# A change to a kernel

A Trainium2 kernel in raw Bass. Each change is traced through the code before it is run; then its result is given, and at the end why.

## The reference

~~~python
import numpy as np
import jax
import jax.numpy as jnp
def _softmax(x, axis=-1):
    return jax.nn.softmax(x, axis=axis)
def _gelu(x):
    return jax.nn.gelu(x, approximate=True)
def _silu(x):
    return jax.nn.silu(x)
def _sigmoid(x):
    return jax.nn.sigmoid(x)
def _layernorm(x, axis=-1, eps=1e-05):
    m = jnp.mean(x, axis=axis, keepdims=True)
    v = jnp.var(x, axis=axis, keepdims=True)
    return (x - m) / jnp.sqrt(v + eps)
def _scatter_add(tgt, idx, src, axis=0):
    return tgt.at[idx].add(src)
def _segment_sum(src, seg, n):
    return jax.ops.segment_sum(src, seg, n)
kernel_name = 'mk_prb_d1_jaxref_r4_553093'
def setup_inputs(seed: int=0):
    np.random.seed(seed)
    _w = jnp.asarray
    def _L0_attn_setup():
        import jax, jax.numpy as jnp
        import numpy as np
        B, N, D_IN, D_OUT, H = (2, 512, 256, 256, 16)
        HEAD_DIM = D_OUT // H
        key = jax.random.key(seed)
        ks = jax.random.split(key, 8)
        s = 0.02
        return {'x': jax.random.normal(ks[0], (B, N, D_IN), dtype=jnp.float32), 'Wq': jax.random.normal(ks[1], (D_IN, D_OUT), dtype=jnp.float32) * s, 'Wk': jax.random.normal(ks[2], (D_IN, D_OUT), dtype=jnp.float32) * s, 'Wv': jax.random.normal(ks[3], (D_IN, D_OUT), dtype=jnp.float32) * s, 'Wo': jax.random.normal(ks[4], (D_OUT, D_OUT), dtype=jnp.float32) * s, 'bo': jnp.zeros((D_OUT,), dtype=jnp.float32), 'w': jax.random.uniform(ks[5], (H,), dtype=jnp.float32), 'v': jax.random.uniform(ks[6], (H,), dtype=jnp.float32)}
    _L0_attn_in = _L0_attn_setup()
    def _L0_ffn_setup():
        import jax, jax.numpy as jnp
        import numpy as np
        E = 8
        TOPK = 2
        SCALE = 2.0
        key = jax.random.key(seed)
        ks = jax.random.split(key, 12)
        B, S, D, F, R = (2, 128, 256, 1024, 16)
        w = lambda k, shp: jax.random.normal(k, shp, dtype=jnp.float32) * 0.02
        return {'hidden_states': jax.random.normal(ks[0], (B, S, D), dtype=jnp.float32), 'gate_w': w(ks[1], (E, D)), 'w_gate': w(ks[2], (F, D)), 'w_up': w(ks[3], (F, D)), 'w_down': w(ks[4], (D, F)), 'A1': w(ks[5], (E, R, D)), 'B1': w(ks[6], (E, F, R)), 'A3': w(ks[7], (E, R, D)), 'B3': w(ks[8], (E, F, R)), 'A2': w(ks[9], (E, R, F)), 'B2': w(ks[10], (E, D, R))}
    _L0_ffn_in = _L0_ffn_setup()
    _d = {'L0_attn_x': _L0_attn_in['x'], 'L0_attn_Wq': _L0_attn_in['Wq'], 'L0_attn_Wk': _L0_attn_in['Wk'], 'L0_attn_Wv': _L0_attn_in['Wv'], 'L0_attn_Wo': _L0_attn_in['Wo'], 'L0_attn_bo': _L0_attn_in['bo'], 'L0_attn_w': _L0_attn_in['w'], 'L0_attn_v': _L0_attn_in['v'], 'L0_ffn_gate_w': _L0_ffn_in['gate_w'], 'L0_ffn_w_gate': _L0_ffn_in['w_gate'], 'L0_ffn_w_up': _L0_ffn_in['w_up'], 'L0_ffn_w_down': _L0_ffn_in['w_down'], 'L0_ffn_A1': _L0_ffn_in['A1'], 'L0_ffn_B1': _L0_ffn_in['B1'], 'L0_ffn_A3': _L0_ffn_in['A3'], 'L0_ffn_B3': _L0_ffn_in['B3'], 'L0_ffn_A2': _L0_ffn_in['A2'], 'L0_ffn_B2': _L0_ffn_in['B2']}
    _x0 = _d['L0_attn_x']
    _d['L0_attn_x'] = jax.random.normal(jax.random.fold_in(jax.random.key(seed), 1), (4, 2048, 256), dtype=_x0.dtype)
    del _x0
    return _d
def reference(L0_attn_x, L0_attn_Wq, L0_attn_Wk, L0_attn_Wv, L0_attn_Wo, L0_attn_bo, L0_attn_w, L0_attn_v, L0_ffn_gate_w, L0_ffn_w_gate, L0_ffn_w_up, L0_ffn_w_down, L0_ffn_A1, L0_ffn_B1, L0_ffn_A3, L0_ffn_B3, L0_ffn_A2, L0_ffn_B2):
    def _L0_attn_ref(x, Wq, Wk, Wv, Wo, bo, w, v):
        import jax, jax.numpy as jnp
        import numpy as np
        B, N, D_IN, D_OUT, H = (2, 512, 256, 256, 16)
        HEAD_DIM = D_OUT // H
        b, n, _ = x.shape
        h = w.shape[0]
        hd = Wq.shape[1] // h
        def proj(W):
            return (x @ W).reshape(b, n, h, hd).transpose(0, 2, 1, 3)
        q, k, val = (proj(Wq), proj(Wk), proj(Wv))
        pos = jnp.arange(n)
        R = jnp.abs(pos[:, None] - pos[None, :]).astype(x.dtype)
        wv = w[:, None, None]
        vv = v[:, None, None]
        R_hat = (1.0 + jnp.exp(vv)) / (1.0 + jnp.exp(vv - wv * R))
        scores = jax.nn.relu(jnp.einsum('bhqd,bhkd->bhqk', q, k)) * R_hat[None]
        causal = jnp.triu(jnp.ones((n, n), dtype=bool), k=1)
        scores = jnp.where(causal[None, None], -jnp.inf, scores)
        attn = jax.nn.softmax(scores / np.sqrt(hd).astype(x.dtype), axis=-1)
        ctx = jnp.einsum('bhqk,bhkd->bhqd', attn, val)
        ctx = ctx.transpose(0, 2, 1, 3).reshape(b, n, h * hd)
        return ctx @ Wo + bo
    def _L0_ffn_ref(hidden_states, gate_w, w_gate, w_up, w_down, A1, B1, A3, B3, A2, B2):
        import jax, jax.numpy as jnp
        import numpy as np
        E = 8
        TOPK = 2
        SCALE = 2.0
        B, S, D = hidden_states.shape
        x = hidden_states.reshape(-1, D)
        N = x.shape[0]
        probs = jax.nn.softmax(x @ gate_w.T, axis=-1)
        vals, idx = jax.lax.top_k(probs, TOPK)
        rw = vals / jnp.sum(vals, axis=-1, keepdims=True)
        weight = jnp.zeros((N, E), x.dtype).at[jnp.arange(N)[:, None], idx].add(rw)
        common_w1 = x @ w_gate.T
        common_w3 = x @ w_up.T
        d1 = jnp.einsum('enr,efr->enf', jnp.einsum('nd,erd->enr', x, A1), B1) * SCALE
        d3 = jnp.einsum('enr,efr->enf', jnp.einsum('nd,erd->enr', x, A3), B3) * SCALE
        act = jax.nn.silu(common_w1[None] + d1) * (common_w3[None] + d3)
        out = jnp.einsum('ne,enf->nf', weight, act) @ w_down.T
        z = jnp.einsum('enf,erf->enr', act, A2)
        out = out + jnp.einsum('ne,enr,edr->nd', weight, z, B2) * SCALE
        return out.reshape(B, S, D)
    x = L0_attn_x
    xn = _layernorm(x, axis=-1)
    x = x + _L0_attn_ref(xn, L0_attn_Wq, L0_attn_Wk, L0_attn_Wv, L0_attn_Wo, L0_attn_bo, L0_attn_w, L0_attn_v) + _L0_ffn_ref(xn, L0_ffn_gate_w, L0_ffn_w_gate, L0_ffn_w_up, L0_ffn_w_down, L0_ffn_A1, L0_ffn_B1, L0_ffn_A3, L0_ffn_B3, L0_ffn_A2, L0_ffn_B2)
    return x
_drawn_inputs = setup_inputs
def setup_inputs(seed=0):
    import zlib
    import numpy as np
    out = dict(_drawn_inputs(seed))
    spreads = {'L0_attn_bo': (0.0, 2.0)}
    factors = {'L0_attn_Wq': 8.0,
     'L0_attn_Wk': 8.0,
     'L0_attn_Wv': 8.0,
     'L0_attn_Wo': 8.0,
     'L0_attn_w': 8.0,
     'L0_attn_v': 8.0,
     'L0_ffn_gate_w': 8.0,
     'L0_ffn_A1': 8.0,
     'L0_ffn_B1': 8.0,
     'L0_ffn_A3': 8.0,
     'L0_ffn_B3': 8.0,
     'L0_ffn_A2': 8.0,
     'L0_ffn_B2': 8.0}
    for name, (base, spread) in spreads.items():
        noise = np.random.default_rng([zlib.crc32(name.encode()), seed]).standard_normal(out[name].shape)
        drawn = base * np.exp(spread * noise) if base else spread * noise
        out[name] = jnp.asarray(drawn.astype(out[name].dtype))
    for name, factor in factors.items():
        out[name] = (out[name] * factor).astype(out[name].dtype)
    return out
~~~

## The kernel

This version passes the check below. Parts that the changes do not touch are left out, as marked.

~~~python
import concourse.bass as bass
from concourse import mybir
from contextlib import ExitStack
F32 = mybir.dt.float32
BF16 = mybir.dt.bfloat16
U32 = mybir.dt.uint32
ALU = mybir.AluOpType
ACT = mybir.ActivationFunctionType
P = 128
B, N, D = 4, 2048, 256
H, HD = 16, 16
F, E, R = 1024, 8, 16
ER = E * R
EPS = 1e-5
LORA_SCALE = 2.0
DT = D // P
FT = F // P
G = 512
GT = G // P
GB = N // G
TT = B * N // P
NP = 3
QK_STORES = 2 * DT * NP
PIECES = ["xT0", "xT1", "v0", "v1", "v2", "v3", "u0", "u1", "q0", "q1", "mask0", "mask1", "weight0", "weight1", "k0", "k1"]
NPC = len(PIECES)
JOBS = [(0, 0)] + [job for f in range(1, FT) for job in ((f, 0), (f - 1, 1))] + [(FT - 1, 1)]
NJ = len(JOBS)
JOB_AT = {job: n for n, job in enumerate(JOBS)}
PIECES_AFTER = {1: (0, 1)} | {n: (n,) for n in range(2, NJ)}
NG1 = B * GB
TABLE = P - 1 + N
ROWS = 8 * HD
class UnitLoads:
    def __init__(self, u, qx, kx, factor, v_ctx, q_parts, k_parts, table, v_dram, qk_in, factor_in, v_in):
        b, h = u // H, u % H
        self.qx, self.kx, self.factor, self.v_ctx = qx, kx, factor, v_ctx
        self.q = q_parts[h, :, :, b * N:(b + 1) * N].rearrange("a d t -> (a d) t")
        self.k = k_parts[h, :, :, b * N:(b + 1) * N]
        self.table_row = bass.AP(tensor=table.tensor, offset=h * TABLE, ap=[[1, P], [1, N]])
        self.v_rows = v_dram[b].rearrange("(t p) d -> p t d", p=P)
        self.qk_in, self.factor_in, self.v_in = qk_in, factor_in, v_in
    def load_qk(self, sp):
        sp.dma_start(self.qx[0:2 * NP * HD, :], self.q.unsqueeze(0).to_broadcast([2, NP * HD, N])).then_inc(self.qk_in, 16)
        sp.dma_start(self.qx[2 * NP * HD:ROWS, :], self.q[0:2 * HD, :]).then_inc(self.qk_in, 16)
        for a, (r0, r1) in enumerate(((0, 3), (3, 6), (6, 8))):
            sp.dma_start(self.kx[r0 * HD:r1 * HD, :], self.k[a:a + 1].to_broadcast([r1 - r0, HD, N])).then_inc(self.qk_in, 16)
    def load_factor(self, sp):
        sp.dma_start(self.factor[:], self.table_row).then_inc(self.factor_in, 16)
    def load_v(self, sp):
        sp.dma_start(self.v_ctx[:], self.v_rows).then_inc(self.v_in, 16)
def ffn_and_projections(nc, x, wq, wk, wv_router, bo, w, v, a13, wg, wu, b1, b3, wd, a2, b2, q_parts, k_parts, v_dram, y_dram, table, ident, early, unit0):
    ctx = ExitStack()
    with ctx:
        def sb(name, shape, dt=F32):
            return ctx.enter_context(nc.sbuf_tensor(name, shape, dt))
        def sem(name):
            return ctx.enter_context(nc.semaphore(name))
# ... lines 58 to 92 left out
        DC = N // P
# ... lines 94 to 97 left out
        ps = ctx.enter_context(nc.psum_tensor("ps", [P, 8, G], F32))
# ... lines 99 to 113 left out
        WEIGHT_LOADS = 7
# ... lines 115 to 117 left out
        def all_groups(engine, prepare, work):
            prepare(0, 0)
            with engine.Fori(0, NG1 // 2 - 1) as pair:
                for i in range(2):
                    work(2 * pair + i, i, True, True)
            work(NG1 - 2, 0, True, False)
            work(NG1 - 1, 1, False, False)
        @block.sync
        def _(sp):
            def load_x(g):
                sp.dma_start(x_sb, x_rows[bass.ds(g, 1)].rearrange("a p t d -> (a p) t d")).then_inc(x_in, 16)
            def store_prepared(g, i):
                for m in range(2 * DT):
                    sp.wait_ge(parts_done, g * (2 * DT) + m + 1)
                    dst = q_parts if m < DT else k_parts
                    heads = slice((m % DT) * H // DT, (m % DT + 1) * H // DT)
                    for a in range(NP):
                        sp.dma_start(dst[heads, a, :, bass.ds(g * G, G)], parts[:, m, a, :]).then_inc(qk_stored, 16)
                sp.wait_ge(piece_out, g * NPC + NPC)
                sp.dma_start(v_rows[bass.ds(g, 1)].rearrange("a p t d -> (a p) t d"), v_sb).then_inc(v_stored, 16)
            def prepare(g, i):
                sp.wait_ge(x_used, 1)
                load_x(1)
                store_prepared(g, i)
            def work(g, i, prepares, loads):
# ... lines 143 to 145 left out
                if prepares:
                    store_prepared(g + 1, 1 - i)
                else:
                    sp.wait_ge(x_used, NG1)
                    sp.wait_ge(piece_psum, (NG1 - 1) * NPC + 2)
# ... lines 151 to 191 left out
            def work(g, i, prepares, loads):
                for n, (f, s) in enumerate(JOBS):
                    pool.wait_ge(act_done, g * NJ + NJ + n - 2)
                    pool.wait_ge(silu_done, g * NJ + n + 1)
                    nc.gpsimd.tensor_tensor(silu_w[:, n % 3, :], silu[:, n % 3, :], weightT[i][:, s, :], ALU.mult).then_inc(silu_w_done, 1)
                    if s == 1 and f >= 1:
                        sum_slots(g, f - 1)
                sum_slots(g, FT - 1)
            def sum_slots(g, f):
                pool.wait_ge(act_done, g * NJ + NJ + JOB_AT[f, 1] + 1)
                pool.wait_ge(y_done, g * 2 + 2)
                nc.gpsimd.tensor_tensor(both[:, f, :], act[:, 0, f, :], act[:, 1, f, :], ALU.add).then_inc(both_done, 1)
            def prepare(g, i):
                pool.wait_ge(table_stored, 32)
            all_groups(pool, prepare, work)
        @block.scalar
        def _(act_e):
# ... lines 209 to 214 left out
            def std_dev(g):
                act_e.wait_ge(stats_done, g + 1)
                nc.scalar.activation(std[:], mean_var[:, :, 1], ACT.Sqrt, bias=eps_col[:]).then_inc(std_done, 1)
            def piece(g, i, k):
                name = PIECES[k]
                what, t = name[:-1], int(name[-1]) if name[-1].isdigit() else 0
                bank = ps[:, 6 + k % 2, :]
                if name == "q0":
# ... lines 223 to 226 left out
                if what in ("q", "k"):
                    m = t + (DT if what == "k" else 0)
                    if m >= 2:
                        act_e.wait_ge(rest_done, g * (2 * DT) + m - 1)
# ... lines 231 to 241 left out
                elif what == "weight":
                    last = copy(weightT[i][:, t, :], bank)
                else:
                    copy(logits[:, t, :], bank[:, D:D + E])
                    last = copy(v_sb[:, t, :], bank[:, 0:D])
                last.then_inc(piece_out, 1)
            def prepare(g, i):
                std_dev(g)
                for k in range(NPC):
                    piece(g, i, k)
            def work(g, i, prepares, loads):
                if prepares:
                    std_dev(g + 1)
                for n, (f, s) in enumerate(JOBS):
                    act_e.wait_ge(silu_w_done, g * NJ + NJ + n - 2)
                    act_e.wait_ge(h_psum, g * NJ + n + 1)
                    nc.scalar.activation(silu[:, n % 3, :], ps[:, 2 * (f % 3), :], ACT.Silu).then_inc(silu_done, 1)
                    for k in PIECES_AFTER.get(n, ()) if prepares else ():
                        piece(g + 1, 1 - i, k)
            all_groups(act_e, prepare, work)
        @block.vector
        def _(dve):
# ... lines 264 to 284 left out
            def decay_factors():
                dve.wait_ge(decay_exp, 2)
                nc.vector.tensor_scalar(factors, factors, 1.0, None, ALU.add).then_inc(decay_step, 1)
                dve.wait_ge(decay_step, 1)
                nc.vector.reciprocal(factors, factors).then_inc(decay_step, 1)
                dve.wait_ge(decay_step, 2)
                nc.vector.scalar_tensor_tensor(out=factors, in0=ev1.unsqueeze(2).to_broadcast([P, H, DC]), scalar=1.0, in1=factors, op0=ALU.add, op1=ALU.mult).then_inc(decay_step, 1)
            def start_y(g, i):
                dve.wait_ge(y_stored, g * 16 + 16)
                nc.vector.tensor_tensor(y_sb[i][:], x_sb, bo_sb[:].unsqueeze(1).to_broadcast([P, GT, D]), ALU.add).then_inc(x_used, 1)
            def split(g, m, out):
                if m == 0:
                    dve.wait_ge(qk_stored, g * (16 * QK_STORES) + 16)
                dve.wait_ge(piece_out, g * NPC + out + 1)
                nc.vector.tensor_copy(parts[:, m, 0, :], qk_f[:, m % 2, :]).then_inc(part1_done, 1)
                dve.wait_ge(part1_done, g * (2 * DT) + m + 1)
                nc.vector.tensor_tensor(rest[:, m % 2, :], qk_f[:, m % 2, :], parts[:, m, 0, :], ALU.subtract).then_inc(rest_done, 1)
                dve.wait_ge(rest_done, g * (2 * DT) + m + 1)
                nc.vector.tensor_copy(parts[:, m, 1, :], rest[:, m % 2, :]).then_inc(part2_done, 1)
                dve.wait_ge(part2_done, g * (2 * DT) + m + 1)
                nc.vector.tensor_tensor(parts[:, m, 2, :], rest[:, m % 2, :], parts[:, m, 1, :], ALU.subtract).then_inc(parts_done, 1)
            def experts(g):
                for t in range(GT):
                    nc.vector.max(top[:, t, :], logits[:, t, :]).then_inc(top_done, 1)
                dve.wait_ge(top_done, g * GT + GT)
                nc.vector.tensor_tensor(dlogit[:], top[:, :, 1], top[:, :, 0], ALU.subtract).then_inc(dl_done, 1)
                for t in range(GT):
                    last = nc.vector.max_index(top_at[:, t, :], top[:, t, :], logits[:, t, :])
                last.then_inc(at_done, 1)
                dve.wait_ge(at_done, g + 1)
                nc.vector.tensor_copy(chosen[:], top_at[:, :, 0:2]).then_inc(chosen_done, 1)
            def masks(g):
                dve.wait_ge(chosen_done, g + 1)
                for s in range(2):
                    for t in range(GT):
                        last = nc.vector.tensor_scalar(mask[:, s, t, :], expert_of[:], chosen[:, t, s:s + 1], None, ALU.is_equal)
                last.then_inc(mask_done, 1)
            def weights(g):
                dve.wait_ge(edl_done, g + 1)
                nc.vector.tensor_scalar(den[:], edl[:], 1.0, None, ALU.add).then_inc(den_done, 1)
                dve.wait_ge(den_done, g + 1)
                nc.vector.reciprocal(rw[:, 0, :], den[:]).then_inc(rw0_done, 1)
                dve.wait_ge(rw0_done, g + 1)
                nc.vector.tensor_tensor(rw[:, 1, :], edl[:], rw[:, 0, :], ALU.mult).then_inc(rw_done, 1)
                dve.wait_ge(rw_done, g + 1)
                nc.vector.tensor_copy(weight[:].rearrange("p s t c -> p (s t) c"),
                                      rw[:].rearrange("p s t -> p (s t)").unsqueeze(2).to_broadcast([P, 2 * GT, P])).then_inc(weight_done, 1)
            def masked(g, i):
                dve.wait_ge(piece_out, g * NPC + PIECES.index("mask1") + 1)
                nc.vector.tensor_tensor(dmask[:], maskT[i][:, 1, :], maskT[i][:, 0, :], ALU.subtract).then_inc(dmask_done, 1)
                for a in range(2):
                    nc.vector.tensor_tensor(loraT[i][:, 0, a, :], uT[:, a, :], maskT[i][:, 0, :], ALU.mult)
                dve.wait_ge(dmask_done, g + 1)
                for a in range(2):
                    last = nc.vector.tensor_tensor(loraT[i][:, 1, a, :], uT[:, a, :], dmask[:], ALU.mult)
                last.then_inc(lora_done, 1)
            EXPERTS_AT = 7
# ... lines 342 to 358 left out
            def work(g, i, prepares, loads):
                if prepares:
                    layer_norm(g + 1, 1 - i)
                for n, (f, s) in enumerate(JOBS):
# ... lines 363 to 365 left out
                    nc.vector.tensor_tensor(act[:, s, f, :], ps[:, 2 * (f % 3) + 1, :], silu_w[:, n % 3, :], ALU.mult).then_inc(act_done, 1)
                    for step in steps.get(n, ()) if prepares else ():
                        step(g + 1, 1 - i)
                for s, z in enumerate((z_a, z_b)):
# ... lines 370 to 379 left out
        def _(pe):
            mm = nc.tensor.matmul
            pe.wait_ge(consts, 3)
            def piece(g, i, k, first=False):
                name = PIECES[k]
                what, t = name[:-1], int(name[-1]) if name[-1].isdigit() else 0
                bank = ps[:, 6 + k % 2, :]
                if k < 2 and not first:
# ... lines 388 to 400 left out
                elif what in ("mask", "weight"):
                    pe.wait_ge(mask_done if what == "mask" else weight_done, g + 1)
                    src = mask if what == "mask" else weight
                    for n in range(GT):
                        last = nc.tensor.transpose(bank[:, n * P:(n + 1) * P], src[:, t, n, :], ident[:])
                else:
                    if first and t == 0:
                        pe.wait_ge(wv_router_in, 16)
# ... lines 409 to 413 left out
            def prepare(g, i):
                for k in range(NPC):
                    piece(g, i, k, first=True)
                pe.wait_ge(weights_in, 16 * WEIGHT_LOADS)
                pe.wait_ge(scaled, 3)
            def work(g, i, prepares, loads):
                pe.wait_ge(lora_done, g + 2)
                for n, (f, s) in enumerate(JOBS):
                    gate, up = ps[:, 2 * (f % 3), :], ps[:, 2 * (f % 3) + 1, :]
                    cols = slice(f * P, (f + 1) * P)
                    if s == 0:
                        if f >= 3:
                            pe.wait_ge(act_done, g * NJ + NJ + JOB_AT[f - 3, 1] + 1)
                        else:
                            pe.wait_ge(act_done, g * NJ + NJ)
                            if f == 2:
                                pe.wait_ge(zm_done, g * 2 + 2)
                        for w, b, out, a in ((wg_sb, b1_sb, gate, 0), (wu_sb, b3_sb, up, 1)):
                            for d in range(DT):
                                mm(out, w[:, d, cols], xnT[i][:, d, :], start=(d == 0), stop=False)
                            last = mm(out, b[:, cols], loraT[i][:, 0, a, :], start=False, stop=True)
                    else:
                        pe.wait_ge(act_done, g * NJ + NJ + JOB_AT[f, 0] + 1)
                        for b, out, a in ((b1_sb, gate, 0), (b3_sb, up, 1)):
                            last = mm(out, b[:, cols], loraT[i][:, 1, a, :], start=False, stop=True, skip_group_check=True)
                    last.then_inc(h_psum, 1)
                    for k in PIECES_AFTER.get(n, ()) if prepares else ():
                        piece(g + 1, 1 - i, k)
                pe.wait_ge(act_done, g * NJ + NJ + JOB_AT[FT - 3, 1] + 1)
                for s in range(2):
                    for f in range(FT):
                        if f >= FT - 2:
                            pe.wait_ge(act_done, g * NJ + NJ + JOB_AT[f, s] + 1)
                        last = mm(ps[:, 4 + s, :], a2_sb[:, f, :], act[:, s, f, :], start=(f == 0), stop=(f == FT - 1))
                    last.then_inc(z_psum, 1)
                if prepares:
                    pe.wait_ge(piece_out, (g + 1) * NPC + NPC)
                pe.wait_ge(both_done, g * FT + FT)
                for n in range(GT):
                    out, tile = ps[:, 6 + n // 2, (n % 2) * D:(n % 2 + 1) * D], slice(n * P, (n + 1) * P)
                    for f in range(FT):
                        mm(out, both[:, f, tile], wd_sb[:, f, :], start=(f == 0), stop=False)
                    if n == 0:
                        pe.wait_ge(z_done, g + 1)
                    last = mm(out, zT[:, tile], b2_sb[:], start=False, stop=True)
                    if n % 2:
                        last.then_inc(y_psum, 1)
            all_groups(pe, prepare, work)
QT = N // P
SLOT = 1024
CHUNK = 512
CB = CHUNK // P // 2
QW = 32
ROWS = 8 * HD
MASKED = -1e30
SM_SCALE = 1.0 / HD ** 0.5
TABLE = P - 1 + N
OG = G // P
QT = N // P
QUAD = 4
NQ = QT // QUAD
SLOT = 1024
CHUNK = QUAD * P
QW = 32
MASKED = -1e30
SM_SCALE = 1.0 / HD ** 0.5
NU = B * H
NTB = 3
NPAIR = 6
HALF = P // 2
NTOP = 32
SLOT_WORK = 75
SECOND_WORK = 126
def attention(nc, q_parts, k_parts, v_dram, y_dram, table, wo, ident, unit0, out):
    ctx = ExitStack()
    with ctx:
        def sb(name, shape, dt=F32):
            return ctx.enter_context(nc.sbuf_tensor(name, shape, dt))
        def sem(name):
            return ctx.enter_context(nc.semaphore(name))
        factor = [unit0.factor, sb("factor1", [P, N])]
        qx = [unit0.qx, sb("qx1", [P, N], BF16)]
        kx = [unit0.kx, sb("kx1", [P, N], BF16)]
        v_ctx = [unit0.v_ctx, sb("v_ctx1", [P, QT, D])]
        vx = [sb(f"vx{i}", [P, QT, QW]) for i in range(2)]
        rows = [sb(f"rows{i}", [P, QUAD, (i + 1) * QUAD * P]) for i in range(NQ)]
        top = sb("row_max", [P, NTOP])
        less_top = sb("less_top", [P, 2, QUAD])
        probs = [sb(f"probs{i}", [P, 2, CHUNK]) for i in range(NPAIR)]
        o_parts = [sb(f"o_parts{i}", [P, NQ, P]) for i in range(2)]
        o_t = [sb(f"o_t{i}", [P, QT, QW]) for i in range(2)]
        inv = sb("inv", [P, 2, QT])
        wo_sb = sb("wo_sb", [P, DT, D])
        ctxT = [sb(f"ctxT{i}", [P, DT, G]) for i in range(2)]
        y = [sb(f"y{i}", [P, GT, D]) for i in range(2)]
        ps = ctx.enter_context(nc.psum_tensor("ps_attn", [P, 8, G], F32))
        ACC = 4 + NTB
        const_step, consts = sem("const_step"), sem("a_consts")
        wo_in = sem("wo_in")
        v_in = [unit0.v_in, sem("v_in1")]
        y_in = [sem(f"y_in{i}") for i in range(2)]
        stored = [sem(f"stored{i}") for i in range(2)]
        qk_in = [unit0.qk_in, sem("qk_in1")]
        factor_in = [unit0.factor_in, sem("factor_in1")]
        vx_done = sem("vx_done")
        s_psum, scaled = sem("s_psum"), sem("s_scaled")
        row_done, diag_done = sem("row_done"), sem("diag_done")
        t_psum, t_read = sem("t_psum"), sem("t_read")
        negated, relu_done, clipped = sem("negated"), sem("relu_done"), sem("clipped")
        pv_done, o_done = sem("pv_done"), sem("o_done")
        inv_done, normed = sem("inv_done"), sem("normed")
        projected = sem("projected")
        NH = NQ // 2
        pairs = [(NQ - 1 - i, i) for i in range(NH)]
        strip = lambda q, r: r if q >= NH else QUAD - 1 - r
        tiles, slots, chunks = [], [], []
        for u in range(NU):
            for half, pair in enumerate(pairs):
                for q in pair:
                    for r in range(QUAD):
                        t = QUAD * q + r
                        first = (t + 2) // 2 * P if (t + 1) * P > SLOT else (t + 1) * P
                        slots += [(len(tiles), 0, first)] + [(len(tiles), first, (t + 1) * P - first)] * (first <= t * P)
                        tiles.append((u, q, r))
                    chunks += [(u, half, [(q, r, k) for r in range(QUAD)]) for k in range(QUAD * q + 1)]
                chunks += [(u, half, [(q, r, QUAD * q + i) for q, i in zip(pair, (i, QUAD - i)) for r in range(i, QUAD)]) for i in range(1, QUAD)]
        NS, NC = len(slots), len(chunks)
        assert all(sorted(strip(q, r) for q, r, k in blocks) == list(range(QUAD)) for u, half, blocks in chunks)
        tile_at = {uqr: n for n, uqr in enumerate(tiles)}
        first_slot = [next(s for s, x in enumerate(slots) if tiles[x[0]][0] == u) for u in range(NU)]
        last_slot = first_slot[1:] + [NS]
        last_slot = [s - 1 for s in last_slot]
        first_chunk = [next(c for c, x in enumerate(chunks) if x[0] == u) for u in range(NU)]
        last_chunk = [c - 1 for c in first_chunk[1:] + [NC]]
        chunk_at = {(u, *block): c for c, (u, half, blocks) in enumerate(chunks) for block in blocks}
        last_of_half = {(u, half): c for c, (u, half, blocks) in enumerate(chunks)}
        ends_tile = lambda s: s + 1 == NS or slots[s + 1][0] != slots[s][0]
        ACT_QUADS = (0,)
        by_act = [n for n, (u, q, r) in enumerate(tiles) if q in ACT_QUADS]
        clipped_at = {n: i + 1 for i, n in enumerate(by_act)}
        row_done_at = {n: i + 1 for i, n in enumerate(n for n in range(len(tiles)) if n not in clipped_at)}
        slot_of = {n: s for s, (n, k0, kn) in enumerate(slots)}
        relu_after, less_after = {}, {}
        for n in by_act:
            u, q, r = tiles[n]
            c = first_chunk[u] + (1, 13)[q] + 2 * r
            relu_after[c] = n
            less_after[c + 2] = n
        pace = [0]
        for s, (n, k0, kn) in enumerate(slots):
            second = SECOND_WORK + (k0 + kn) // 2 if ends_tile(s) and n not in clipped_at else 0
            pace.append(pace[-1] + SLOT_WORK + kn + second)
        def row_free(s):
            n, k0, kn = slots[s]
            u, q, r = tiles[n]
            return max(chunk_at[u - 1, q, r, k] for k in range(k0 // P, (k0 + kn) // P)) if u else -1
        freed = [max([-1] + [row_free(x) for x in range(max(0, s - 8), s)]) for s in range(NS)]
        BATCH, LAG_P, LAG_E, LAG_F = 2, 2, 0, 4
        LEAD = 0.68 * pace[-1] / NU
        batch_after = {c: range(c - LAG_P - BATCH + 1, c - LAG_P + 1) for c in range(BATCH - 1 + LAG_P, NC, BATCH)}
        batch_after[NC - 1] = range(max(max(ks) for ks in batch_after.values()) + 1, NC) if NC - 1 not in batch_after else range(min(batch_after[NC - 1]), NC)
        output_at = {k: c for c, ks in batch_after.items() for k in ks}
        boundary = lambda c: min(x for x in batch_after if x >= min(c, NC - 1))
        evac_after, fold_after, ctx_after, proj_after = {}, {}, {}, {}
        for u in range(NU):
            for half in range(2):
                c = output_at[last_of_half[u, half]]
                evac_after.setdefault(min((c + LAG_E) | 1, NC - 1), []).append((u, half))
            fold_after.setdefault(boundary(c + LAG_F), []).append(u)
        evacs_before = {c: sum(output_at[last_of_half[u, half]] < c for u in range(NU) for half in range(2)) for c in batch_after}
        for b in range(B):
            for g in range(GB):
                c = first_chunk[H * (b + 1) + 3 * g + 2] if b + 1 < B else NC
                for d in range(DT):
                    ctx_after.setdefault(boundary(c + 3 + 8 * d), []).append((b, g, d))
                for half in range(2):
                    proj_after.setdefault(boundary(c + 19 + 8 * half), []).append((b, g, half))
        made, made_at = 0, {}
        def next_slots(c, progress):
            nonlocal made
            first = made
            while made < NS and (pace[made] <= progress * pace[-1] / NC + LEAD or c == NC - 1) and (made < 2 or row_free(made - 2) <= c):
                made += 1
            return range(first, made)
        slots_first, slots_between = next_slots(-1, 0), {}
        outputs = 0
        for c in range(NC):
            for k in batch_after.get(c, ()):
                slots_between[k] = next_slots(c, outputs)
                outputs += 1
            made_at[c] = made
        assert made == NS
        norm_before, add_after = {}, {}
        for c, us in fold_after.items():
            if c < NC - 1:
                norm_before.setdefault(min(made_at[c] + 2, NS), []).extend(us)
        for c, ks in proj_after.items():
            if c < NC - 1:
                add_after.setdefault(made_at[c] - 1, []).extend(ks)
        ring, read_count = [], {}
        for c in range(NC):
            if c % 2:
                ring += [("half", (c // 2, h)) for h in range(2)]
            if c < NC - 1:
                ring += [("fold", u) for u in fold_after.get(c, ())]
                ring += [("ctx", k) for k in ctx_after.get(c, ())]
                ring += [("proj", k) for k in proj_after.get(c, ())]
        ring.append(("fold", NU - 1))
        for g in range(GB):
            ring += [("ctx", (B - 1, g, d)) for d in range(DT)]
            if g:
                ring += [("proj", (B - 1, g - 1, half)) for half in range(2)]
        ring += [("proj", (B - 1, GB - 1, half)) for half in range(2)]
        ring_at = {x: i for i, x in enumerate(ring)}
        counts = {"read": 0, "proj": 0}
        for kind, i in ring:
            what = "proj" if kind == "proj" else "read"
            counts[what] += 1
            read_count[kind, i] = counts[what]
        assert len(ring_at) == len(ring) and read_count["proj", (B - 1, GB - 1, 1)] == B * GB * 2
        def bank_of(kind, i):
            return ps[:, 4 + ring_at[kind, i] % NTB, :]
        def wait_for_bank(pe, kind, i):
            at = ring_at[kind, i] - NTB
            if at >= 0:
                was = ring[at]
                pe.wait_ge(projected if was[0] == "proj" else t_read, read_count[was])
        LOADS = 5
        v_rows = [v_dram[b].rearrange("(t p) d -> p t d", p=P) for b in range(B)]
        y_rows = y_dram.rearrange("b (g t p) d -> b g p t d", p=P, t=GT)
        out_rows = out.rearrange("b (g t p) d -> b g p t d", p=P, t=GT)
        block = ctx.enter_context(nc.Block())
        @block.sync
        def _(sp):
            def unit(u):
                return UnitLoads(u, qx[u % 2], kx[u % 2], factor[u % 2], v_ctx[u // H % 2], q_parts, k_parts, table, v_dram, qk_in[u % 2], factor_in[u % 2], v_in[u // H % 2])
            def load_y(b, g):
                n = b * GB + g
                if n >= 2:
                    sp.wait_ge(stored[n % 2], 16 * (n // 2))
                sp.dma_start(y[n % 2][:], y_rows[b, g]).then_inc(y_in[n % 2], 16)
            def store(b, g):
                n = b * GB + g
                sp.wait_ge(projected, 2 * n + 2)
                sp.dma_start(out_rows[b, g], y[n % 2][:]).then_inc(stored[n % 2], 16)
            unit(1).load_factor(sp)
            unit(1).load_qk(sp)
            sp.dma_start(wo_sb[:], wo.rearrange("(t p) c -> p t c", p=P)).then_inc(wo_in, 16)
            for g in range(2):
                load_y(0, g)
            unit(H).load_v(sp)
            for u in range(2, NU):
                sp.wait_ge(s_psum, last_slot[u - 2] + 1)
                unit(u).load_qk(sp)
                sp.wait_ge(scaled, last_slot[u - 2] + 1)
                unit(u).load_factor(sp)
                b, i = u // H - 1, u % H
                if b >= 0 and i >= 5 and (i - 5) % 3 == 0:
                    g = (i - 5) // 3
                    store(b, g)
                    n = b * GB + g + 2
                    load_y(n // GB, n % GB)
                if b >= 0 and i == 15 and b + 2 < B:
                    sp.wait_ge(t_read, read_count["ctx", (b, GB - 1, DT - 1)])
                    unit((b + 2) * H).load_v(sp)
            for g in range(GB):
                store(B - 1, g)
                if g + 2 < GB:
                    load_y(B - 1, g + 2)
            for i in range(2):
                sp.wait_ge(stored[i], 16 * (B * GB // 2))
        @block.gpsimd
        def _(pool):
            for i in range(2):
                nc.gpsimd.memset(vx[i][:], 0.0).then_inc(const_step, 1)
            pool.wait_ge(const_step, 2)
            for i in range(2):
                nc.gpsimd.memset(vx[i][:, :, HD:HD + 1], 1.0).then_inc(consts, 1)
            pool.wait_ge(consts, 2)
            for n, (u, q, r) in enumerate(tiles):
                b, h, t = u // H, u % H, QUAD * q + r
                if n % QT == 0:
                    if h == 0:
                        pool.wait_ge(v_in[b % 2], 16 * (b // 2 + 1))
                    if u >= 2:
                        pool.wait_ge(pv_done, last_chunk[u - 2] + 1)
                    nc.gpsimd.tensor_copy(vx[u % 2][:, :, 0:HD], v_ctx[b % 2][:, :, h * HD:(h + 1) * HD]).then_inc(vx_done, 1)
                diag = rows[q][:, r, t * P:(t + 1) * P]
                if n in clipped_at:
                    pool.wait_ge(clipped, clipped_at[n])
                else:
                    pool.wait_ge(row_done, row_done_at[n])
                nc.gpsimd.affine_select(out=diag, in_=diag, compare_op=ALU.is_ge, fill=MASKED, base=0,
                                        pattern=[[-1, P]], channel_multiplier=1).then_inc(diag_done, 1)
        @block.scalar
        def _(act_e):
            def read(kind, i, dst, src, func, scale=1.0):
                act_e.wait_ge(t_psum, ring_at[kind, i] + 1)
                nc.scalar.activation(dst, src, func, scale=scale).then_inc(t_read, 1)
            def exponent(j, h):
                if j >= NPAIR:
                    act_e.wait_ge(pv_done, 2 * (j - NPAIR) + 2)
                read("half", (j, h), probs[j % NPAIR][:, h, :], bank_of("half", (j, h)), ACT.Exp, SM_SCALE)
            def negate(n):
                s = slot_of[n]
                act_e.wait_ge(scaled, s + QUAD)
                nc.scalar.activation(less_top[:, (clipped_at[n] - 1) // QUAD % 2, :], top[:, s % NTOP:s % NTOP + QUAD], ACT.Copy, scale=-1.0).then_inc(negated, 1)
            def relu(n):
                u, q, r = tiles[n]
                row = rows[q][:, r, 0:(QUAD * q + r + 1) * P]
                act_e.wait_ge(scaled, slot_of[n] + 1)
                nc.scalar.activation(row, row, ACT.Relu).then_inc(relu_done, 1)
            def less_max(n):
                u, q, r = tiles[n]
                i = clipped_at[n] - 1
                row = rows[q][:, r, 0:(QUAD * q + r + 1) * P]
                act_e.wait_ge(negated, i // QUAD + 1)
                act_e.wait_ge(relu_done, i + 1)
                nc.scalar.activation(row, row, ACT.Identity, bias=less_top[:, i // QUAD % 2, r:r + 1]).then_inc(clipped, 1)
            def accumulated(u, half):
                q1, q0 = pairs[half]
                if u >= 2 and half == 0:
                    act_e.wait_ge(t_psum, ring_at["fold", u - 2] + 1)
                act_e.wait_ge(pv_done, max(batch_after[output_at[last_of_half[u, half]]]) + 1)
                nc.scalar.activation(o_parts[u % 2][:, q0:q1 + 1:q1 - q0, :], ps[:, ACC, :].rearrange("p (q c) -> p q c", c=P)[:, q0:q1 + 1:q1 - q0, :],
                                     ACT.Copy).then_inc(o_done, 1)
            def folded(u):
                if u >= 2:
                    act_e.wait_ge(normed, u - 1)
                act_e.wait_ge(t_psum, ring_at["fold", u] + 1)
                o, bank = o_t[u % 2][:].rearrange("p (q r) c -> p q r c", r=QUAD), bank_of("fold", u).rearrange("p (q r c) -> p q r c", r=QUAD, c=QW)
                nc.scalar.activation(o[:, 0:NH], bank[:, 0:NH, ::-1, :], ACT.Copy)
                nc.scalar.activation(o[:, NH:NQ], bank[:, NH:NQ], ACT.Copy).then_inc(t_read, 1)
            def ctx_in(b, g, d):
                n = b * GB + g
                if n >= 2 and d == 0:
                    act_e.wait_ge(t_psum, ring_at["proj", (n // GB if n % GB >= 2 else b - 1, (n - 2) % GB, 1)] + 1)
                read("ctx", (b, g, d), ctxT[n % 2][:, d, :], bank_of("ctx", (b, g, d)), ACT.Copy)
            for c in range(1, NC, 2):
                for h in range(2):
                    exponent(c // 2, h)
                if c == NC - 1:
                    break
                for u, half in evac_after.get(c, ()):
                    accumulated(u, half)
                if c in less_after:
                    less_max(less_after[c])
                if c in relu_after:
                    n = relu_after[c]
                    if tiles[n][2] == 0:
                        negate(n)
                    relu(n)
                for u in fold_after.get(c, ()):
                    folded(u)
                for k in ctx_after.get(c, ()):
                    ctx_in(*k)
            for u, half in evac_after[NC - 1]:
                accumulated(u, half)
            folded(NU - 1)
            for g in range(GB):
                for d in range(DT):
                    ctx_in(B - 1, g, d)
        @block.vector
        def _(dve):
            def scale(s):
                n, k0, kn = slots[s]
                u, q, r = tiles[n]
                if s == first_slot[u]:
                    dve.wait_ge(factor_in[u % 2], 16 * (u // 2 + 1))
                if row_free(s) > freed[s]:
                    dve.wait_ge(t_psum, ring_at["half", (row_free(s) // 2, 1)] + 1)
                if k0:
                    dve.wait_ge(scaled, s)
                dve.wait_ge(s_psum, s + 1)
                at_k0 = (QUAD * q + r) * P + P - 1 - k0
                f = factor[u % 2]
                f = f[:, at_k0::-1] if at_k0 == kn - 1 else f[:, at_k0:at_k0 - kn:-1]
                nc.vector.tensor_tensor_reduce(out=rows[q][:, r, k0:k0 + kn], in0=ps[:, 2 * (s % 2):2 * (s % 2) + 2, :].rearrange("p a b -> p (a b)")[:, 0:kn],
                                               in1=f, scale=1.0, scalar=top[:, (s - 1) % NTOP:(s - 1) % NTOP + 1] if k0 else 0.0,
                                               op0=ALU.mult, op1=ALU.max, accum_out=top[:, s % NTOP:s % NTOP + 1]).then_inc(scaled, 1)
            def less_max(s):
                n, k0, kn = slots[s]
                u, q, r = tiles[n]
                if n in clipped_at:
                    return
                row = rows[q][:, r, 0:k0 + kn]
                dve.wait_ge(scaled, s + 1)
                nc.vector.tensor_scalar(row, row, 0.0, top[:, s % NTOP:s % NTOP + 1], ALU.max, ALU.subtract).then_inc(row_done, 1)
            def invert(u):
                dve.wait_ge(t_read, read_count["fold", u])
                nc.vector.reciprocal(inv[:, u % 2, :], o_t[u % 2][:, :, HD]).then_inc(inv_done, 1)
            def normalise(u):
                b, h = u // H, u % H
                dve.wait_ge(inv_done, u + 1)
                nc.vector.tensor_tensor(v_ctx[b % 2][:, :, h * HD:(h + 1) * HD], o_t[u % 2][:, :, 0:HD],
                                        inv[:, u % 2, :].unsqueeze(2).to_broadcast([P, QT, HD]), ALU.mult).then_inc(normed, 1)
            def add(b, g, half):
                n = b * GB + g
                if half == 0:
                    dve.wait_ge(y_in[n % 2], 16 * (n // 2 + 1))
                dve.wait_ge(t_psum, ring_at["proj", (b, g, half)] + 1)
                y2 = y[n % 2][:, 2 * half:2 * half + 2, :].rearrange("p t d -> p (t d)")
                nc.vector.tensor_tensor(y2, bank_of("proj", (b, g, half)), y2, ALU.add).then_inc(projected, 1)
            for s in range(NS):
                for u in norm_before.get(s, ()):
                    invert(u)
                scale(s)
                for u in norm_before.get(s, ()):
                    normalise(u)
                if s and ends_tile(s - 1):
                    less_max(s - 1)
                for k in add_after.get(s, ()):
                    add(*k)
            less_max(NS - 1)
            for u in norm_before.get(NS, []) + [NU - 1]:
                invert(u)
                normalise(u)
            for g in range(GB):
                for half in range(2):
                    add(B - 1, g, half)
        @block.tensor
        def _(pe):
            mm = nc.tensor.matmul
            pe.wait_ge(consts, 2)
            def scores(s):
                n, k0, kn = slots[s]
                u, q, r = tiles[n]
                if s == first_slot[u]:
                    pe.wait_ge(qk_in[u % 2], 16 * LOADS * (u // 2 + 1))
                if s >= 2:
                    pe.wait_ge(scaled, s - 1)
                for i, k in enumerate(range(k0, k0 + kn, G)):
                    wd = min(G, k0 + kn - k)
                    for a in range(0, P, QW):
                        at = (QUAD * q + r) * P + a
                        last = mm(ps[a:a + QW, 2 * (s % 2) + i, 0:wd], qx[u % 2][:, at:at + QW], kx[u % 2][:, k:k + wd], start=True, stop=True)
                last.then_inc(s_psum, 1)
            def wait_for_rows(c):
                u, half, blocks = chunks[c]
                for q in sorted({q for q, r, k in blocks}):
                    n = tile_at[u, q, QUAD - 1]
                    if blocks[0][2] == 0 and n in clipped_at:
                        pe.wait_ge(clipped, clipped_at[n])
                    elif blocks[0][2] == 0:
                        pe.wait_ge(row_done, row_done_at[n])
                    if blocks[-1][2] >= QUAD * q:
                        pe.wait_ge(diag_done, n + 1)
            def transposed(j):
                for c in (2 * j, 2 * j + 1):
                    wait_for_rows(c)
                for h in range(2):
                    wait_for_bank(pe, "half", (j, h))
                last = {}
                for c in (2 * j, 2 * j + 1):
                    u, half, blocks = chunks[c]
                    for q, r, k in blocks:
                        at = (QUAD * (c % 2) + strip(q, r)) * HALF
                        for h, own in enumerate((slice(0, HALF), slice(HALF, P))):
                            last[h] = nc.tensor.transpose(bank_of("half", (j, h))[:, at:at + HALF], rows[q][own, r, k * P:(k + 1) * P], ident[own, own])
                        if c % 2 and (q, r, k) == blocks[-1]:
                            last[0].then_inc(t_psum, 1)
                            last[1].then_inc(t_psum, 1)
            def probs_of(c, a):
                at = (QUAD * (c % 2) + a) * HALF
                return probs[c // 2 % NPAIR][:, :, at:at + HALF]
            def output(c):
                u, half, blocks = chunks[c]
                if c == first_chunk[u]:
                    pe.wait_ge(vx_done, u + 1)
                if c == min(batch_after[output_at[c]]) and evacs_before[output_at[c]]:
                    pe.wait_ge(o_done, evacs_before[output_at[c]])
                pe.wait_ge(t_read, read_count["half", (c // 2, 1)])
                for q, r, k in blocks:
                    a = strip(q, r)
                    last = mm(ps[a * QW:(a + 1) * QW, ACC, q * P:(q + 1) * P].rearrange("p (h c) -> p h c", h=2), vx[u % 2][:, k, :], probs_of(c, a),
                              start=(k == 0 and q >= NH), stop=(k == QUAD * q + r), skip_group_check=(q < NH))
                last.then_inc(pv_done, 1)
            def folded(u):
                pe.wait_ge(o_done, 2 * u + 2)
                wait_for_bank(pe, "fold", u)
                for q in range(NQ):
                    last = nc.tensor.transpose(bank_of("fold", u)[:, q * P:(q + 1) * P], o_parts[u % 2][:, q, :], ident[:])
                last.then_inc(t_psum, 1)
            def ctx_transposed(b, g, d):
                pe.wait_ge(normed, H * (b + 1))
                wait_for_bank(pe, "ctx", (b, g, d))
                for i in range(GT):
                    last = nc.tensor.transpose(bank_of("ctx", (b, g, d))[:, i * P:(i + 1) * P], v_ctx[b % 2][:, g * GT + i, d * P:(d + 1) * P], ident[:])
                last.then_inc(t_psum, 1)
            def project(b, g, half):
                n = b * GB + g
                if n == 0:
                    pe.wait_ge(wo_in, 16)
                pe.wait_ge(t_read, read_count["ctx", (b, g, DT - 1)])
                wait_for_bank(pe, "proj", (b, g, half))
                for i in range(2):
                    for d in range(DT):
                        last = mm(bank_of("proj", (b, g, half))[:, i * D:(i + 1) * D], ctxT[n % 2][:, d, (2 * half + i) * P:(2 * half + i + 1) * P], wo_sb[:, d, :],
                                  start=(d == 0), stop=(d == DT - 1))
                last.then_inc(t_psum, 1)
            for s in slots_first:
                scores(s)
            for c in range(NC):
                if c % 2:
                    transposed(c // 2)
                for k in batch_after.get(c, ()):
                    for s in slots_between[k]:
                        scores(s)
                    output(k)
                if c == NC - 1:
                    break
                for u in fold_after.get(c, ()):
                    folded(u)
                for k in ctx_after.get(c, ()):
                    ctx_transposed(*k)
                for k in proj_after.get(c, ()):
                    project(*k)
            folded(NU - 1)
# ... lines 932 to 939 left out
def program(nc, x, wq, wk, wv_router, wo, bo, w, v, a13, wg, wu, b1, b3, wd, a2, b2, out):
    ctx = ExitStack()
    with ctx:
        q_parts = nc.dram_tensor("q_parts", [H, NP, HD, B * N], BF16, kind="Internal").ap()
        k_parts = nc.dram_tensor("k_parts", [H, NP, HD, B * N], BF16, kind="Internal").ap()
        table = nc.dram_tensor("table", [H, TABLE], F32, kind="Internal").ap()
        y_dram = nc.dram_tensor("y_dram", [B, N, D], F32, kind="Internal").ap()
        v_dram = nc.dram_tensor("v_dram", [B, N, D], F32, kind="Internal").ap()
        ident = ctx.enter_context(nc.sbuf_tensor("ident", [P, P], F32))
        early = ctx.enter_context(nc.sbuf_tensor("early", [P, 8 * GT * D], F32))
        qk_in, factor_in, v_in = (ctx.enter_context(nc.semaphore(n)) for n in ("qk_in0", "factor_in0", "v_in0"))
# ... lines 951 to 954 left out
def kernel(**inputs):
# ... lines 956 to 970 left out
    args = {n: nc.dram_tensor(n, t.shape, F32, kind="ExternalInput").ap() for n, t in arrays.items()}
    out = nc.dram_tensor("out", [B, N, D], F32, kind="ExternalOutput").ap()
# ... lines 973 to 975 left out
~~~

## The check

Each version is built for the chip and then run in the instruction-level simulator with its race detector on. The run must end, and the outputs must be finite and agree with the reference within bounds. A version can fail by a data race, a semaphore race, a deadlock, NaN or inf, wrong values, a read of memory that it has not written, or a refusal by the build. The simulator fills memory that was never written with NaN and refuses most reads of bytes that still belong to an earlier tile. The race detector takes semaphore waits and drains, with what follows from them, as order. Queue order serves between TensorE's matmuls and transposes, except in the row-tile case below; on another engine it does not order a compute instruction's write after an earlier compute instruction's read, whatever the distance. It also counts as data races, when nothing orders them, two engines on one PSUM bank and 32-partition quadrant, reads included; two matmuls from different row tiles of one tiling mode into one bank and quadrant; and two Pool instructions in which different Q7 cores both read or both write the same 16 partitions, the cores being counted from each operand's start partition. A wait on an engine's compute instruction covers its earlier compute instructions. Most reads of SBUF or PSUM bytes last written under another tensor's name are refused, padding included.

## Change 1, to the kernel above

~~~diff
--- before.py
+++ after.py
@@ -556,9 +556,9 @@
         relu_after, less_after = {}, {}
         for n in by_act:
             u, q, r = tiles[n]
-            c = first_chunk[u] + (1, 13)[q] + 2 * r
-            relu_after[c] = n
-            less_after[c + 2] = n
+            relu_at, less_at = ((-5, -3, -1, 1), (3, 5, 7, 9)) if q == 0 else ((11, 13, 15, 17), (19, 21, 23, 23))
+            relu_after.setdefault(max(first_chunk[u] + relu_at[r], 1), []).append(n)
+            less_after.setdefault(first_chunk[u] + less_at[r], []).append(n)
         pace = [0]
         for s, (n, k0, kn) in enumerate(slots):
             second = SECOND_WORK + (k0 + kn) // 2 if ends_tile(s) and n not in clipped_at else 0
@@ -756,13 +756,12 @@
                     break
                 for u, half in evac_after.get(c, ()):
                     accumulated(u, half)
-                if c in less_after:
-                    less_max(less_after[c])
-                if c in relu_after:
-                    n = relu_after[c]
-                    if tiles[n][2] == 0:
+                for n in less_after.get(c, ()):
+                    less_max(n)
+                for n in relu_after.get(c, ()):
+                    relu(n)
+                    if tiles[n][2] == QUAD - 1:
                         negate(n)
-                    relu(n)
                 for u in fold_after.get(c, ()):
                     folded(u)
                 for k in ctx_after.get(c, ()):
~~~

### Trace

1. The diff, in order.
   - Hunk 1: for the ACT-handled tiles (`q == 0`), relu moves from `first_chunk[u]` + 1, 3, 5, 7 to −5, −3, −1, 1, floored at 1. `less_max` stays at +3, 5, 7, 9. Both dicts now hold lists.
   - Hunk 2: the scalar loop runs the lists, less first, then relu. `negate(n)` follows `relu(n)` and fires for `tiles[n][2] == QUAD - 1`, no longer for r == 0. This touches `rows[0]`, `top`, `less_top`, `negated`, `relu_done` and `clipped`.

2. Geometry. Half 0 of a unit has 13 + 1 + 3 = 17 chunks and half 1 has 9 + 5 + 3 = 17, so `first_chunk[u]` = 34u, which is even, and every key is odd. Slots per unit are q=3: 8, q=0: 4 (kn 128, 256, 384, 512), q=2: 8, q=1: 4, or 24 in all. The q=0 slots are 24u+8 to 24u+11. No key is dropped: the loop visits odd c, and the last relu, at 34·63+1, is far below NC−1.

3. List order. For u=0 all four relus land on c=1, appended r=0 to 3. Unit 1 uses 29, 31, 33 and 35. Relus therefore run in `by_act` order, and `relu_done >= i + 1` counts the right ones. `negate` at 34u+1 precedes the first `less_max` at 34u+3, so `negated >= i // QUAD + 1` is reachable.

4. Can the earlier relu deadlock? At c=34u−5 ACT waits `scaled >= 24u+9`. Pace per unit is 12240 (q=3) + 1580 (q=0) + 9168 (q=2) + 5796 (q=1) = 28784. LEAD is 19573 and each chunk is worth 846.6. Slot 24u+8 starts at relative pace 12240, so it needs outputs >= 34u−8, since (12240−19573)/846.6 = −8.66. At c=34u−5 the batch is outputs 34u−8 and 34u−7, so the slot is issued there. Slot 24u+11 starts at 13233, which needs 34u−7, in the same batch. `row_free` for `rows[0]` is at most 34(u−1)+16, which has passed.

5. Can PE reach that batch while ACT is stopped at the relu? ACT has already issued both exponents of c=34u−5. `transposed` there needs banks three ring entries back, which belong to earlier reads. With a `proj` entry at 34u−7 the second half's predecessor is the earlier ("half", 1), also read. On DVE, the add of that proj falls at slot 24u+7 and depends only on PE work at 34u−7. `invert(u-2)` waits on a fold read at 34(u−1)+5, earlier on ACT. No cycle here. For u=0, `slots_first` admits every slot with starting pace up to 19573, covering all four.

6. Relu in place against other users of `rows[0]`. DVE writes the row, then ACT passes `scaled >= slot + 1`. PE's reads of the old unit precede the DVE write through `row_free` and `t_psum`. Pool's `affine_select` still waits `clipped`, and PE waits `clipped` and `diag_done`. This closes.

7. `negate` now receives the tile with r = 3. Its body is untouched: `s = slot_of[n]`, `act_e.wait_ge(scaled, s + QUAD)`, source `top[:, s % NTOP:s % NTOP + QUAD]`. Before, n was the r=0 tile, s = 24u+8, and the four columns were the maxima of r=0 to 3. Now s = 24u+11, so the columns belong to slots 24u+11, +12, +13 and +14. For u=0 that is `top[:, 11:15]` instead of `top[:, 8:12]`.

8. Could this be unbounded, blocked or racy before it is wrong? s % 32 is 11, 3, 27 or 19, so the slice ends at 31 at most: in bounds. `scaled >= 24u+15` needs slot 24u+14, relative pace 13820+715+1289 = 15824, needing outputs >= 34u−4, which PE issues before 34u+3. Those columns are all written by then. They are reused by slots 24u+43 to 24u+46, which are unit u+1's q=2 and q=1 rows. DVE writes those after `t_psum` for unit u's half-1 chunks, and PE reaches these only past the `clipped` wait. No race and no hang.

9. What `less_max` subtracts. Its bias is `less_top[:, ..., r:r + 1]`. Row r=0, query p, gets −max of query 384+p. Row r=1 gets the maximum of the first part of t=8 (query 1024+p), row r=2 the full maximum of t=8, and row r=3 the first-part maximum of t=9.

10. Does softmax hide that? A per-row constant cancels mathematically, because column HD of `vx` accumulates the sum and `invert` divides by it. It cancels only while the exponentials stay in range, so magnitudes decide. Wq and Wk have standard deviation 0.16 and xn is layer-normalised over 256, so q and k are about 2.56. A dot over 16 is about 26 in standard deviation. `R_hat` rises to 1 + exp(v), with v uniform times 8 over 16 heads. A head with v near 5 has about 150, and one near 7 over 1000.

11. Run query 0. Causally it sees only key 0, with distance 0 and `R_hat` = 1, so its value is of order 26 and often 0 after relu. The constant taken off in such a head is the maximum of query 384 over hundreds of keys, roughly 3·26·150 = 11700. The exponent is 0.25·(26 − 11700), near −2900, and `Exp` gives 0. Masked entries hold −1e30 and also give 0. The `HD` column sum is 0, `nc.vector.reciprocal(inv...)` gives inf, and `normalise` forms 0·inf = NaN. Rows whose true maximum exceeds the borrowed one by more than about 355 overflow to inf instead. Many queries of the first 512 in every high-v head meet one of the two.

12. `less_top` reuse: parity alternates per unit, and the reads of u−2 are long finished by way of `clipped` and the PE waits. The left-out lines (partly left out: kernel, layer_norm, piece, prepare, program, work) concern mainly the first phase and do not define `negate`.

13. Weighing. Synchronisation holds at each changed place. The one fault is `negate` called with the r=3 tile while it still treats its argument as the first of four. It is deterministic on every schedule. The shift would be harmless at small scores, but these input factors push the sum to zero or past fp32 range, so the forecast is a non-finite value rather than a finite mismatch.

Verdict before the run: it produces NaN or inf (chance of passing: 4 in 100).

### Result

The version produced NaN or inf.

~~~text
NonfiniteError: dt.float32@ps_attn_set+2048:[[4096, 128], [1, 512]]_acted has 132 nonfinite elements, 0.201416015625%
~~~

## Trying a fix

Step 7 found it. The message's offset 2048 and 512 columns are bank 4, first of the ring, read whole by `exponent`; 132 of 65536 nonfinite elements fit step 11's overflow to inf. `negate` must start at the r=0 slot, `QUAD - 1` earlier.

~~~diff
--- before.py
+++ after.py
@@ -716,5 +716,5 @@
                 read("half", (j, h), probs[j % NPAIR][:, h, :], bank_of("half", (j, h)), ACT.Exp, SM_SCALE)
             def negate(n):
-                s = slot_of[n]
+                s = slot_of[n] - QUAD + 1
                 act_e.wait_ge(scaled, s + QUAD)
                 nc.scalar.activation(less_top[:, (clipped_at[n] - 1) // QUAD % 2, :], top[:, s % NTOP:s % NTOP + QUAD], ACT.Copy, scale=-1.0).then_inc(negated, 1)
~~~

With n the r=3 tile, s becomes 24u+8, so the four columns are again the maxima of r=0 to 3. The wait becomes 24u+12, the count the preceding relu already requires, so it adds no blocking. s % 32 is 8, 0, 24 or 16, keeping the slice in bounds, and the `less_top` parity is unchanged. The remaining risk is a deadlock or race from the earlier relus that the nonfinite value hid; the traced slot order speaks against it. Chance of passing: 92 in 100.

The patched version passed the check.

The pass confirms that the one shifted slot index removes the nonfinite values; it was not run on a chip. The patch cures the fault: it adds no order, since the relu of r=3 already waits for the same `scaled` count, and all the moved relus stay. Nothing is given up. The pass by itself does not confirm that `exponent` produced the message: `ctx_in` also reads a whole ring bank, but with `ACT.Copy`, where the message points to `Exp`.

## Why change 1 failed

The deciding rule comes from the code: `negate` counts its four columns from the slot of its argument. Wrong columns make a wrong shift, and softmax cancels a per-row shift only while its exponentials stay in fp32 range. The original kernel was protected by calling `negate` at `tiles[n][2] == 0`, where its argument was the group's first tile.

The values on a chip would be wrong too, since the wrong columns are plain addresses and the Trainium skill's ScalarE page gives `func(scale * in + bias)`; not run there.

The trace in hindsight. The trace's forecast was right. Step 7 decided it, with step 9 giving the borrowed rows; the slot, pace and column counts of steps 2, 4, 7 and 8 recount correctly.

Step 11 worked out the zero-sum route and gave overflow one sentence. The message points to overflow at `Exp`, which comes before `reciprocal` in a unit; whether zero sums also arise was not shown. Its "Many queries of the first 512 in every high-v head" is an estimate. The patched version keeps the moved relus, so its pass settles the ordering doubts of steps 4 to 6 for the simulator only. Step 8 weighed the columns of slots 24u+11 to 24u+14, of which `negate` in the patched version reads only the first.

To carry over. When a call that handles a group is given another member of the group as its argument, check every index and wait count inside the callee that is derived from its argument. Then ask whether a wrong softmax shift keeps the exponentials within fp32 range.
